# A change to a kernel

A Trainium2 kernel in Tile. Each change is traced through the code before it is run; then its result is given, and at the end why.

## The reference

~~~python
import numpy as np
import jax
import jax.numpy as jnp
def _softmax(x, axis=-1):
    return jax.nn.softmax(x, axis=axis)
def _gelu(x):
    return jax.nn.gelu(x, approximate=True)
def _silu(x):
    return jax.nn.silu(x)
def _sigmoid(x):
    return jax.nn.sigmoid(x)
def _layernorm(x, axis=-1, eps=1e-05):
    m = jnp.mean(x, axis=axis, keepdims=True)
    v = jnp.var(x, axis=axis, keepdims=True)
    return (x - m) / jnp.sqrt(v + eps)
def _scatter_add(tgt, idx, src, axis=0):
    return tgt.at[idx].add(src)
def _segment_sum(src, seg, n):
    return jax.ops.segment_sum(src, seg, n)
kernel_name = 'mk_cond_resid_d1_seqx_r2_4806c4'
def setup_inputs(seed: int=0):
    np.random.seed(seed)
    _w = jnp.asarray
    def _rec_inputs():
        import jax
        import jax.numpy as jnp
        _rk = jax.random.key(seed)
        x = 0.000341 + 1 * jax.random.normal(jax.random.fold_in(_rk, 1), (4, 1024, 512), jnp.float32)
        _lenS = 1024 - jax.random.randint(jax.random.fold_in(_rk, 7), (4,), 0, max(1, 1024 // 4) + 1, jnp.int32)
        _lenS2 = 1024 - jax.random.randint(jax.random.fold_in(_rk, 8), (4,), 0, max(1, 1024 // 4) + 1, jnp.int32)
        cond_512 = -0.003599 + 1.01223 * jax.random.normal(jax.random.fold_in(_rk, 11), (4, 256), jnp.float32)
        return (x, cond_512)
    x, cond_512 = _rec_inputs()
    def _L0_cond_setup():
        import jax, jax.numpy as jnp
        import numpy as np
        B, L, D = (8, 1024, 512)
        key = jax.random.key(seed)
        k0, k1, k2, k3 = jax.random.split(key, 4)
        hidden0 = jax.random.normal(k0, (B, D // 2), dtype=jnp.float32)
        hidden1 = jax.random.normal(k1, (B, D // 2), dtype=jnp.float32)
        x = jax.random.normal(k2, (B, L, D), dtype=jnp.float32)
        W = jax.random.normal(k3, (3 * D, D), dtype=jnp.float32) * (1.0 / np.sqrt(3 * D))
        b = jnp.zeros((D,), dtype=jnp.float32)
        return {'hidden0': hidden0, 'hidden1': hidden1, 'x': x, 'W': W, 'b': b}
    _L0_cond_all = _L0_cond_setup()
    _L0_cond_in = {k: v for k, v in _L0_cond_all.items() if k in ('W', 'b')}
    del _L0_cond_all
    return {'x': x, 'cond_512': cond_512, 'L0_cond_W': _L0_cond_in['W'], 'L0_cond_b': _L0_cond_in['b']}
def reference(x, cond_512, L0_cond_W, L0_cond_b):
    import jax
    import jax.numpy as jnp
    def _L0_cond_ref(hidden0, hidden1, x, W, b):
        import jax, jax.numpy as jnp
        import numpy as np
        B, L, D = (8, 1024, 512)
        hidden = jnp.concatenate([hidden0, hidden1], axis=-1)
        x_mean = jnp.mean(x, axis=1, keepdims=True)
        ones_L = jnp.ones((1, L, 1), dtype=x.dtype)
        fused = jnp.concatenate([x, x_mean * ones_L, hidden[:, None, :] * ones_L], axis=-1)
        relation = jax.nn.relu(jnp.einsum('bld,do->blo', fused, W) + b)
        return relation
    x = x + _L0_cond_ref(cond_512, cond_512, x, L0_cond_W, L0_cond_b)
    return x
_drawn_inputs = setup_inputs
def setup_inputs(seed=0):
    import zlib
    import numpy as np
    out = dict(_drawn_inputs(seed))
    spreads = {'L0_cond_b': (0.0, 0.1)}
    factors = {}
    for name, (base, spread) in spreads.items():
        noise = np.random.default_rng([zlib.crc32(name.encode()), seed]).standard_normal(out[name].shape)
        drawn = base * np.exp(spread * noise) if base else spread * noise
        out[name] = jnp.asarray(drawn.astype(out[name].dtype))
    for name, factor in factors.items():
        out[name] = (out[name] * factor).astype(out[name].dtype)
    return out
~~~

## The kernel

This version passes the check below.

~~~python
from contextlib import ExitStack
import concourse.bass as bass
import concourse.tile as tile
from concourse import mybir
from concourse._compat import with_exitstack
from concourse.masks import make_identity
F32 = mybir.dt.float32
F32R = mybir.dt.float32r
BF16 = mybir.dt.bfloat16
AF = mybir.ActivationFunctionType
ALU = mybir.AluOpType
AX = mybir.AxisListType
PSUM = bass.MemoryType.PSUM
PE_UNITS = (0, 1, 2, 3)
WAYS = "KKKKKKKKKKKKBBBBBBIIIIIIIIIIIIII"
ORDER = """
relu X0.0 W0 W1 X0.1 X0.2 W2 W3 C fill fill fill fill fill fill y0@d T0.2 T0.3 X1.1 T0.0 T0.1 X1.0 B h0.0 V h0.1
l0.0@d wh0r@d wh0l@a wh1l@d wh1r@a Z4.0 Z4.1 wl0r@p l0.1@d fill fill fill p0.0.0 h0.2 p0.0.1 wl0l@d Z4.2 Z4.3
p0.1.0 wl1l@p y1@d T1.3 T1.0 T1.2 wl1r@d T1.1 p0.1.1 p0.0.2 h1.1 y2@d y3@d T2.2 M2 M3 h1.0 T2.1 T2.0 h1.3 p1.1.2
h0.3 l1.3@d p1.0.2 M0 M1 h1.2 p0.1.2 l1.0@d T2.3 wh2@d h2.0 p1.1.0 l0.3@d p1.0.0 wh3@a p1.0.1 wl2@d p0.2.0 h2.2
Z5.2 Z5.3 p0.3.1 wl3@p t2 t3 p1.2.0 h2.1 l0.2@d p0.3.0 l1.1@d h2.3 p0.2.2 l1.2@d p1.2.2 t1 p1.1.1 l2.1@d p0.2.1
l2.0@d p1.3.0 p1.3.2 l2.3@d p0.3.2 l2.2@d p1.2.1 y4@d y5@d y6@d y7@d T3.1 T3.3 h3.1 T3.0 ac0@p T3.2 K0@a l3.1@d
Z5.0 Z5.1 p2.3 h3.0 t0 h3.3 p2.1 ac1@p g0.0 l3.3@d p3.0 l3.0@d d0.0 p1.3.1 p3.3 Z6.2 Z6.3 K1@a p2.2 h3.2 p5.0
g0.1 l3.2@d g1.0 p3.1 d0.1 T4.0 Z6.0 Z6.1 p6.1 T4.3 p6.3 d1.0 as0 h4.0 p4.1 T4.1 to0 p3.2 g2.0 m0.0 p2.0 K3@a
m0.1 p5.2 h4.3 T4.2 p4.3 g1.1 h4.1 p5.1 d1.1 m0.2 Z7.0 Z7.1 K2@a p5.3 m0.3 h4.2 Z7.2 Z7.3 p6.0 l4.3@p l4.0@d f0
p7.3 l4.2@d g2.1 l4.1@p p6.2 fa0 p4.2 vh0 d2.0 K5@a T5.1 p4.0 p8.2 vl0 h5.1 p7.1 T5.3 K6@a l5.1@p p8.1 T5.0 h5.3
p8.0 d2.1 K4@a pb0 T5.2 p10.0 h5.0 l5.3@p bc0@a p7.2 l5.0@d Z8.2 Z8.3 h5.2 p9.2 T6.1 as1 to1 X3.0 p11.1 b0@p
Z8.0 Z8.1 m1.0 p8.3 T6.0 X5.1 b1@p p10.2 X2.1 K8@a m1.1 p9.3 h6.1 b3@p l5.2@d p11.2 r1 m1.2 p7.0 l6.1@p T6.2
p10.3 K7@a p13.2 h6.0 m1.3 b2@p p9.1 h6.2 T6.3 f1 p10.1 b5@p fa1 Z9.0 Z9.1 h6.3 p11.0 T7.1 vh1 p9.0 l6.3@p r5
p11.3 vl1 h7.1 p12.0 l6.0@d K9@a l7.1@p l6.2@d p12.2 K10@a r2 T7.3 p12.3 r0 pb1 T7.2 K11@a p13.0 F0 h7.3 p12.1
T7.0 bc1@a b4@p p15.2 h7.2 K12@d p14.3 h7.0 T8.1 as2 p14.1 to2 F2 r3 p15.0 m2.0 r4 p16.3 m2.1 r12 b7@p S2 p13.3
X3.1 m2.2 S0 p17.1 l7.3@p m2.3 Z9.2 Z9.3 p14.2 l7.0@d f2 X5.0 p17.0 F4 l7.2@d g3.0 X2.0 p13.1 fa2 F1 p17.3 T8.0
vh2 p14.0 h8.1 vl2 F5 h8.0 p15.3 K13@d r7 p16.0 T8.3 l8.1@p S5 p16.1 X4.1 K14@d pb2 S1 d3.0 p16.2 T8.2 bc2@a
p15.1 P18 l8.0@d F3 p17.2 g3.1 P19 p18.2 K17@d h8.3 d3.1 S3 p18.0 T9.1 X4.0 P22 p19.2 h8.2 l8.3@p T9.0 p19.0 r17
h9.1 p22.2 l8.2@d b10@p as3 p19.1 K15@d X6.1 T9.2 p22.0 P20 b6@p h9.0 p18.1 T9.3 h9.2 p18.3 K16@d p22.3 h9.3 F18
p19.3 P21 to3 b8@p m3.0 r10 S18 p22.1 P23 X6.0 m3.1 p20.2 r6 b11@p m3.2 p20.1 r15 r14 p23.3 m3.3 F6 p20.0 F22 f3
p21.3 l9.1@p fa3 p21.1 F19 vh3 F17 p23.1 vl3 p20.3 F7 p23.0 F20 pb3 p21.0 l9.3@p S7 bc3@a S19 p21.2 P27 S17
p23.2 F15 P25 S4 F21 r16 p27.2 F23 S21 P24 p27.1 S6 r13 l9.2@d p27.0 r8 l9.0@d P28 p27.3 F8 p25.0 F27 F16 p28.0
S8 P31r S15 P26 p25.2 X7.1 F10 p31.1r S22 p31.3r X7.0 p24.0 F12 p24.3 p25.3 b9@p S12 p31.0r p31.2r p24.2 F14 r9
p25.1 p24.1 F13 S14 p26.2 S10 F24 p26.3 F9 F25 P29 p26.0 F31r S25 P30 p29.2 S9 S31r p26.1 S27 p28.2 S20 F26 S23
p28.3 S26 P31l r11 p28.1 S24 F11 p29.1 F28 p29.3 S11 p30.0 S13 p30.3 S16 S28 p30.1 p30.2 p29.0 F30 p31.0l F29
p31.1l S30 p31.3l p31.2l S29 F31l S31l
""".split()
@with_exitstack
def kernel_body(
    ctx: ExitStack,
    tc: tile.TileContext,
    x: bass.AP,
    cond: bass.AP,
    W: bass.AP,
    b: bass.AP,
    out: bass.AP,
):
    nc = tc.nc
    B, L, D = x.shape
    H = cond.shape[1]
    P, Q, NQ = 128, 32, 4
    J = D // P
    KH = H // P
    NK = L // P
    NT = B * NK
    LAST = NT - 1
    HALF = D // 2
    S_BUFS, O_BANKS, Z_BUFS, X_SLOTS, PARKS = 14, 5, 3, 6, 12
    E = 4
    UNITS = [(0, 1), (1, 1), (2, 2), (4, 4)] + [(t, 4) for t in range(NK, NT, 4)]
    BY_PE = PE_UNITS
    X_SLOT = [2, 3, 4, 5, 0, 1, 2, 3]
    X_PARTS = {0: [(0, 1), (1, 1), (2, 2)]}
    W_SLOT, COND_SLOT = 0, 1
    big = ctx.enter_context(tc.tile_pool(name="big", bufs=1))
    banks = ctx.enter_context(tc.tile_pool(name="banks", bufs=1, space=PSUM))
    ctx.enter_context(tc.manual_schedule())
    def sb(name, shape, dtype=F32):
        return big.tile(shape, dtype, name=name)
    xs = [sb(f"x{i}", [P, 4, D]) for i in range(X_SLOTS)]
    zs = [sb(f"z{i}", [P, 4 * NQ, P]) for i in range(Z_BUFS)]
    w_hi = sb("w_hi", [P, J, D], F32R)
    w_lo = sb("w_lo", [P, J, D], F32R)
    w_mean = sb("w_mean", [P, J, D])
    his = [sb(f"hi{i}", [P, D], F32R) for i in range(S_BUFS)]
    los = [sb(f"lo{i}", [P, D], F32R) for i in range(S_BUFS)]
    parks = [sb(f"o{i}", [P, D]) for i in range(PARKS)]
    biases = [sb(f"bias{r}", [P, D]) for r in range(B)]
    wc = sb("wc", [P, KH, D])
    turned = [sb(f"xT{i}", [P, D]) for i in range(2)]
    terms = [sb(f"term{i}", [P, D]) for i in range(2)]
    conds = [sb(f"cond{i}", [P, D]) for i in range(2)]
    fold = sb("fold", [P // 2, D])
    v_acc = sb("v_acc", [P, D], F32R)
    b_sb = sb("b_sb", [P, D])
    c_sb = biases[B - 1][:Q, :H]
    ones = sb("ones", [P, P], F32R)
    warm = sb("warm", [P, P], BF16)
    cT = sb("cT", [P, KH, Q])
    sums = sb("sums", [P, B, J, 4])
    tot = sb("tot", [P, B, J])
    pre = sb("pre", [P, J, 2])
    one = sb("one", [P, 1])
    ident = terms[1][:, :P]
    ps_o = [banks.tile([P, D], F32, name=f"po{i}") for i in range(O_BANKS)]
    ps_x = [banks.tile([P, D], F32, name=f"px{i}") for i in range(2)]
    acc = banks.tile([P, D], F32, name="acc")
    nc_of = {"d": nc.vector, "a": nc.scalar, "p": nc.gpsimd}
    xv = x.rearrange("r (k p) d -> r p k d", p=P)
    ov = out.rearrange("r (k p) d -> r p k d", p=P)
    zv = x.rearrange("r (n t) (i d) -> r i t n d", t=Q, i=NQ)
    Wv = W.rearrange("(s q j e) o -> s j q e o", s=3, j=J, e=E)
    nc.vector.memset(warm, 0.0)
    nc.vector.memset(one, 1.0)
    nc.vector.memset(c_sb, 0.0)
    nc.vector.memset(sums, 0.0)
    make_identity(nc, ident)
    nc.gpsimd.memset(b_sb, 0.0)
    nc.gpsimd.memset(ones.bitcast(F32), 1.0)
    def fill():
        nc.tensor.matmul(
            acc, lhsT=warm, rhs=warm.rearrange("p (o d) -> p o d", o=1).to_broadcast([P, 4, P]),
            start=True, stop=True,
        )
    tasks = {}
    def task(name):
        def put(f):
            assert name not in tasks, name
            tasks[name] = f
        return put
    def dma(e, **kw):
        (nc.scalar if e == "a" else nc.sync).dma_start(**kw)
    def x_tile(t):
        return xs[X_SLOT[t // 4]][:, t % 4, :]
    unit_of = [u for u, (_, n) in enumerate(UNITS) for _ in range(n)]
    row_units = [[u for u, (t, _) in enumerate(UNITS) if t // NK == r] for r in range(B)]
    place, used = {}, 0
    for u, (t0, n) in enumerate(UNITS):
        for j in range(J):
            place[u, j] = (used + j * n // 4) % S_BUFS, j * n % 4 * P
        used += n
    def z_of(u):
        return (u - len(BY_PE)) % Z_BUFS
    @task("relu")
    def _(e):
        nc.scalar.activation(one, one, AF.Relu)
    for u, (t0, n) in enumerate(UNITS):
        r, k0 = divmod(t0, NK)
        if u in BY_PE:
            continue
        z = zs[z_of(u)]
        for i in range(NQ):
            @task(f"Z{u}.{i}")
            def _(e, z=z, r=r, i=i, k0=k0, n=n):
                dma(e, out=z[i * Q : (i + 1) * Q, : n * NQ], in_=zv[r, i, :, k0 * NQ : (k0 + n) * NQ, :])
    for j in range(J):
        @task(f"W{j}")
        def _(e, j=j):
            dma(e, out=xs[W_SLOT][:, j], in_=Wv[0, j])
        @task(f"M{j}")
        def _(e, j=j):
            dma(e, out=w_mean[:, j], in_=Wv[1, j])
    @task("V")
    def _(e):
        dma(
            e, out=xs[COND_SLOT].rearrange("p (s k) o -> p s k o", s=2),
            in_=W[2 * D : 3 * D].rearrange("(s p k) o -> p s k o", p=P, k=KH),
        )
    @task("C")
    def _(e):
        dma(e, out=c_sb[:B], in_=cond)
    @task("B")
    def _(e):
        dma(e, out=b_sb[0:1, :], in_=b.rearrange("(o d) -> o d", o=1))
    for g in range(NT // 4):
        for h, (i, n) in enumerate(X_PARTS.get(g, [(0, 2), (2, 2)])):
            @task(f"X{g}.{h}")
            def _(e, g=g, i=i, n=n):
                r, k = divmod(4 * g + i, NK)
                dma(e, out=xs[X_SLOT[g]][:, i : i + n], in_=xv[r, :, k : k + n, :])
    for j in range(J):
        for h, d in (("", slice(0, D)), ("l", slice(0, HALF)), ("r", slice(HALF, D))):
            @task(f"wh{j}{h}")
            def _(e, j=j, d=d):
                src, dst = xs[W_SLOT][:, j, d], w_hi[:, j, d]
                if e == "a":
                    nc.scalar.activation(dst, src, AF.Copy)
                else:
                    nc_of[e].tensor_copy(dst, src)
            @task(f"wl{j}{h}")
            def _(e, j=j, d=d):
                nc_of[e].tensor_tensor(w_lo[:, j, d], xs[W_SLOT][:, j, d], w_hi[:, j, d].bitcast(F32), ALU.subtract)
    def gathered(t):
        return parks[PARKS - 1 - t]
    for t in range(sum(UNITS[u][1] for u in BY_PE)):
        for h, js in (("", slice(0, J)), ("l", slice(0, 2)), ("r", slice(2, J))):
            @task(f"y{t}{h}")
            def _(e, t=t, js=js):
                dst = gathered(t).rearrange("p (j q e) -> p j q e", j=J, e=E)[:, js]
                src = x_tile(t).rearrange("p (q j e) -> p j q e", j=J, e=E)[:, js]
                if e == "a":
                    nc.scalar.activation(dst, src, AF.Copy)
                else:
                    nc_of[e].tensor_copy(dst, src)
    for u, (t0, n) in enumerate(UNITS):
        r = t0 // NK
        s = row_units[r].index(u)
        for j in range(J):
            buf, col = place[u, j]
            m = n * P
            if n == 1:
                xT = ps_x[u % 2][:, j * m : (j + 1) * m]
            elif n == 2:
                xT = (ps_o[4], acc)[j // 2][:, j % 2 * m : (j % 2 + 1) * m]
            elif u in BY_PE:
                xT = (*ps_x, ps_o[4], acc)[j]
            else:
                xT = (turned if j % 2 else ps_x)[j // 2]
            @task(f"T{u}.{j}")
            def _(e, u=u, j=j, t0=t0, n=n, xT=xT):
                if u in BY_PE:
                    for i in range(n):
                        v = gathered(t0 + i)[:, j * P : (j + 1) * P]
                        nc.tensor.transpose(xT[:, i * P : (i + 1) * P], v, ident)
                    return
                nc.vector.transpose(
                    xT.rearrange("p (n q e) -> p n q e", q=Q // E, e=E), zs[z_of(u)][:, : n * NQ].rearrange("p n (q j e) -> p n j q e", j=J, e=E)[:, :, j]
                )
            @task(f"h{u}.{j}")
            def _(e, r=r, j=j, s=s, xT=xT, buf=buf, col=col, m=m):
                nc.scalar.activation(
                    his[buf][:, col : col + m], xT, AF.Copy, accum_out=sums[:, r, j, s : s + 1]
                )
            @task(f"l{u}.{j}")
            def _(e, xT=xT, buf=buf, col=col, m=m):
                nc_of[e].tensor_tensor(
                    los[buf][:, col : col + m], xT, his[buf][:, col : col + m].bitcast(F32), ALU.subtract
                )
    for q in range(NQ):
        @task(f"t{q}")
        def _(e, q=q):
            nc.vector.transpose(
                cT[q * Q : (q + 1) * Q],
                c_sb.rearrange("r (q a k) -> r q k a", q=NQ, k=KH)[:, q],
            )
    for k in range(KH):
        @task(f"ac{k}")
        def _(e, k=k):
            nc_of[e].tensor_tensor(wc[:, k], xs[COND_SLOT][:, k], xs[COND_SLOT][:, KH + k], ALU.add)
    for r in range(B):
        for k in range(KH):
            @task(f"g{r}.{k}")
            def _(e, r=r, k=k):
                nc.scalar.activation(terms[k], wc[:, k], AF.Copy, scale=cT[:, k, r : r + 1])
            @task(f"d{r}.{k}")
            def _(e, r=r, k=k):
                nc.gpsimd.tensor_tensor(conds[r % 2], conds[r % 2] if k else b_sb, terms[k], ALU.add)
        @task(f"to{r}")
        def _(e, r=r, n=len(row_units[r])):
            add, v = nc.gpsimd.tensor_tensor, sums[:, r]
            if n == 4:
                add(pre, v[:, :, :2], v[:, :, 2:], ALU.add)
                v = pre
            add(tot[:, r], v[:, :, 0], v[:, :, 1], ALU.add)
            nc.gpsimd.tensor_scalar(tot[:, r], tot[:, r], 1.0 / L, None, ALU.mult)
        @task(f"as{r}")
        def _(e, r=r):
            nc.scalar.activation(acc, conds[r % 2], AF.Copy)
        for j in range(J):
            @task(f"m{r}.{j}")
            def _(e, r=r, j=j):
                nc.vector.scalar_tensor_tensor(
                    acc, w_mean[:, j, :], tot[:, r, j : j + 1], acc, ALU.mult, ALU.add
                )
        low, high = slice(0, P // 2), slice(P // 2, P)
        @task(f"f{r}")
        def _(e, low=low, high=high):
            nc.scalar.activation(fold, acc[high], AF.Copy)
        @task(f"fa{r}")
        def _(e, low=low):
            nc.vector.tensor_tensor(acc[low], acc[low], fold, ALU.add)
        @task(f"vh{r}")
        def _(e, low=low):
            nc.scalar.activation(v_acc[low], acc[low], AF.Copy)
        @task(f"vl{r}")
        def _(e, low=low, high=high):
            nc.vector.tensor_tensor(v_acc[high], acc[low], v_acc[low].bitcast(F32), ALU.subtract)
        @task(f"pb{r}")
        def _(e):
            nc.tensor.matmul(acc, lhsT=ones, rhs=v_acc, start=True, stop=True)
        @task(f"bc{r}")
        def _(e, r=r):
            nc.scalar.activation(biases[r], acc, AF.Copy)
    done = []
    def bank(t, h=0):
        return ps_o[(t + h) % O_BANKS]
    def product(t, j, n, h=None):
        u = unit_of[t]
        buf, col = place[u, j]
        a = (his, los, his)[n][buf]
        col += (t - UNITS[u][0]) * P
        m = (w_hi, w_hi, w_lo)[n][:, j]
        v = bank(t, h or 0)
        if h is not None:
            m, v = m[:, h * HALF : (h + 1) * HALF], v[:, :HALF]
        key = (t, h)
        nc.tensor.matmul(
            v, lhsT=a[:, col : col + P], rhs=m, start=WAYS[t] != "I" and key not in done,
            stop=done.count(key) == 3 * J - 1, skip_group_check=True,
        )
        done.append(key)
    for t in range(NT):
        for j in range(J):
            for n in range(3):
                @task(f"p{t}.{j}.{n}")
                def _(e, t=t, j=j, n=n):
                    product(t, j, n)
            @task(f"p{t}.{j}")
            def _(e, t=t, j=j):
                for n in range(3):
                    product(t, j, n)
            for h in range(2):
                @task(f"p{t}.{j}{'lr'[h]}")
                def _(e, t=t, j=j, h=h):
                    for n in range(3):
                        product(t, j, n, h)
    park_of = {t: i % PARKS for i, t in enumerate(t for t in range(NT) if WAYS[t] != "I")}
    for t in range(NT):
        r, k = divmod(t, NK)
        if t == LAST:
            for h in range(2):
                d = slice(h * HALF, (h + 1) * HALF)
                @task(f"P{t}{'lr'[h]}")
                def _(e, t=t, r=r, h=h, d=d):
                    nc.scalar.activation(bank(t, h)[:, :HALF], biases[r][:, d], AF.Copy)
                @task(f"F{t}{'lr'[h]}")
                def _(e, t=t, h=h, d=d):
                    nc.vector.scalar_tensor_tensor(
                        x_tile(t)[:, d], bank(t, h)[:, :HALF], 0.0, x_tile(t)[:, d], ALU.max, ALU.add
                    )
                @task(f"S{t}{'lr'[h]}")
                def _(e, t=t, r=r, k=k, d=d):
                    dma(e, out=ov[r, :, k, d], in_=x_tile(t)[:, d])
            continue
        @task(f"S{t}")
        def _(e, t=t, r=r, k=k):
            dma(e, out=ov[r, :, k, :], in_=x_tile(t))
        if WAYS[t] == "I":
            @task(f"P{t}")
            def _(e, t=t, r=r):
                nc.scalar.activation(bank(t), biases[r], AF.Copy)
            @task(f"F{t}")
            def _(e, t=t):
                nc.vector.scalar_tensor_tensor(x_tile(t), bank(t), 0.0, x_tile(t), ALU.max, ALU.add)
            continue
        o = parks[park_of[t]]
        if WAYS[t] == "K":
            @task(f"K{t}")
            def _(e, t=t, o=o):
                if e == "d":
                    nc.vector.tensor_copy(o, bank(t))
                else:
                    nc.scalar.activation(o, bank(t), AF.Copy)
            @task(f"b{t}")
            def _(e, o=o, r=r):
                nc_of[e].tensor_tensor(o, o, biases[r], ALU.add)
        else:
            @task(f"K{t}")
            def _(e, t=t, o=o, r=r):
                nc.vector.tensor_tensor(o, bank(t), biases[r], ALU.add)
        @task(f"r{t}")
        def _(e, o=o):
            nc.scalar.activation(o, o, AF.Relu)
        @task(f"F{t}")
        def _(e, t=t, o=o):
            nc.gpsimd.tensor_tensor(x_tile(t), o, x_tile(t), ALU.add)
        @task(f"G{t}")
        def _(e, t=t, o=o):
            nc.vector.scalar_tensor_tensor(x_tile(t), o, 0.0, x_tile(t), ALU.max, ALU.add)
    for name in ORDER:
        if name == "fill":
            fill()
            continue
        name, _, engine = name.partition("@")
        tasks.pop(name)(engine)
_INS = ["x", "cond_512", "L0_cond_W", "L0_cond_b"]
_OUTS = [((4, 1024, 512), "float32")]
def kernel(**inputs):
    import numpy as _np
    import concourse.bacc as _bacc
    import concourse.tile as _tile
    from concourse import mybir as _mybir
    from concourse.bass_utils import run_bass_kernel_spmd as _run
    nc = _bacc.Bacc("TRN2", target_bir_lowering=False, num_devices=1)
    arrays, args = {}, []
    for name in _INS:
        a = _np.ascontiguousarray(inputs[name])
        arrays[f"in_{name}_dram"] = a
        args.append(nc.dram_tensor(f"in_{name}_dram", a.shape, _mybir.dt.from_np(a.dtype), kind="ExternalInput").ap())
    for i, (shape, dtype) in enumerate(_OUTS):
        dt = _mybir.dt.from_np(_np.dtype(dtype))
        args.append(nc.dram_tensor(f"out_{i}_dram", shape, dt, kind="ExternalOutput").ap())
    with _tile.TileContext(nc) as tc:
        kernel_body(tc, *args)
    r = _run(nc, [arrays], core_ids=[0])
    return r.results[0]["out_0_dram"]
~~~

## The check

Each version is built for the chip and then run in the instruction-level simulator with its race detector on. The run must end, and the outputs must be finite and agree with the reference within bounds. A version can fail by a data race, a semaphore race, a deadlock, NaN or inf, wrong values, a read of memory that it has not written, or a refusal by the build. The simulator fills memory that was never written with NaN and refuses most reads of bytes that still belong to an earlier tile. Tile gives a tile its slot at its first write; tiles of one tag take their slots in the order in which the code first writes them, while other ready work may be reordered; a deadlock over slots is found when the kernel is built.

## Change 1, to the kernel above

~~~diff
--- before.py
+++ after.py
@@ -11,35 +11,34 @@
 ALU = mybir.AluOpType
 AX = mybir.AxisListType
 PSUM = bass.MemoryType.PSUM
-PE_UNITS = (0, 1, 2, 3)
-WAYS = "KKKKKKKKKKKKBBBBBBIIIIIIIIIIIIII"
+WAYS = "KKKKKKKKKKKKBBBBBBBBBBBBBBBBIIII"
 ORDER = """
-relu X0.0 W0 W1 X0.1 X0.2 W2 W3 C fill fill fill fill fill fill y0@d T0.2 T0.3 X1.1 T0.0 T0.1 X1.0 B h0.0 V h0.1
-l0.0@d wh0r@d wh0l@a wh1l@d wh1r@a Z4.0 Z4.1 wl0r@p l0.1@d fill fill fill p0.0.0 h0.2 p0.0.1 wl0l@d Z4.2 Z4.3
-p0.1.0 wl1l@p y1@d T1.3 T1.0 T1.2 wl1r@d T1.1 p0.1.1 p0.0.2 h1.1 y2@d y3@d T2.2 M2 M3 h1.0 T2.1 T2.0 h1.3 p1.1.2
-h0.3 l1.3@d p1.0.2 M0 M1 h1.2 p0.1.2 l1.0@d T2.3 wh2@d h2.0 p1.1.0 l0.3@d p1.0.0 wh3@a p1.0.1 wl2@d p0.2.0 h2.2
-Z5.2 Z5.3 p0.3.1 wl3@p t2 t3 p1.2.0 h2.1 l0.2@d p0.3.0 l1.1@d h2.3 p0.2.2 l1.2@d p1.2.2 t1 p1.1.1 l2.1@d p0.2.1
-l2.0@d p1.3.0 p1.3.2 l2.3@d p0.3.2 l2.2@d p1.2.1 y4@d y5@d y6@d y7@d T3.1 T3.3 h3.1 T3.0 ac0@p T3.2 K0@a l3.1@d
-Z5.0 Z5.1 p2.3 h3.0 t0 h3.3 p2.1 ac1@p g0.0 l3.3@d p3.0 l3.0@d d0.0 p1.3.1 p3.3 Z6.2 Z6.3 K1@a p2.2 h3.2 p5.0
-g0.1 l3.2@d g1.0 p3.1 d0.1 T4.0 Z6.0 Z6.1 p6.1 T4.3 p6.3 d1.0 as0 h4.0 p4.1 T4.1 to0 p3.2 g2.0 m0.0 p2.0 K3@a
-m0.1 p5.2 h4.3 T4.2 p4.3 g1.1 h4.1 p5.1 d1.1 m0.2 Z7.0 Z7.1 K2@a p5.3 m0.3 h4.2 Z7.2 Z7.3 p6.0 l4.3@p l4.0@d f0
-p7.3 l4.2@d g2.1 l4.1@p p6.2 fa0 p4.2 vh0 d2.0 K5@a T5.1 p4.0 p8.2 vl0 h5.1 p7.1 T5.3 K6@a l5.1@p p8.1 T5.0 h5.3
-p8.0 d2.1 K4@a pb0 T5.2 p10.0 h5.0 l5.3@p bc0@a p7.2 l5.0@d Z8.2 Z8.3 h5.2 p9.2 T6.1 as1 to1 X3.0 p11.1 b0@p
-Z8.0 Z8.1 m1.0 p8.3 T6.0 X5.1 b1@p p10.2 X2.1 K8@a m1.1 p9.3 h6.1 b3@p l5.2@d p11.2 r1 m1.2 p7.0 l6.1@p T6.2
-p10.3 K7@a p13.2 h6.0 m1.3 b2@p p9.1 h6.2 T6.3 f1 p10.1 b5@p fa1 Z9.0 Z9.1 h6.3 p11.0 T7.1 vh1 p9.0 l6.3@p r5
-p11.3 vl1 h7.1 p12.0 l6.0@d K9@a l7.1@p l6.2@d p12.2 K10@a r2 T7.3 p12.3 r0 pb1 T7.2 K11@a p13.0 F0 h7.3 p12.1
-T7.0 bc1@a b4@p p15.2 h7.2 K12@d p14.3 h7.0 T8.1 as2 p14.1 to2 F2 r3 p15.0 m2.0 r4 p16.3 m2.1 r12 b7@p S2 p13.3
-X3.1 m2.2 S0 p17.1 l7.3@p m2.3 Z9.2 Z9.3 p14.2 l7.0@d f2 X5.0 p17.0 F4 l7.2@d g3.0 X2.0 p13.1 fa2 F1 p17.3 T8.0
-vh2 p14.0 h8.1 vl2 F5 h8.0 p15.3 K13@d r7 p16.0 T8.3 l8.1@p S5 p16.1 X4.1 K14@d pb2 S1 d3.0 p16.2 T8.2 bc2@a
-p15.1 P18 l8.0@d F3 p17.2 g3.1 P19 p18.2 K17@d h8.3 d3.1 S3 p18.0 T9.1 X4.0 P22 p19.2 h8.2 l8.3@p T9.0 p19.0 r17
-h9.1 p22.2 l8.2@d b10@p as3 p19.1 K15@d X6.1 T9.2 p22.0 P20 b6@p h9.0 p18.1 T9.3 h9.2 p18.3 K16@d p22.3 h9.3 F18
-p19.3 P21 to3 b8@p m3.0 r10 S18 p22.1 P23 X6.0 m3.1 p20.2 r6 b11@p m3.2 p20.1 r15 r14 p23.3 m3.3 F6 p20.0 F22 f3
-p21.3 l9.1@p fa3 p21.1 F19 vh3 F17 p23.1 vl3 p20.3 F7 p23.0 F20 pb3 p21.0 l9.3@p S7 bc3@a S19 p21.2 P27 S17
-p23.2 F15 P25 S4 F21 r16 p27.2 F23 S21 P24 p27.1 S6 r13 l9.2@d p27.0 r8 l9.0@d P28 p27.3 F8 p25.0 F27 F16 p28.0
-S8 P31r S15 P26 p25.2 X7.1 F10 p31.1r S22 p31.3r X7.0 p24.0 F12 p24.3 p25.3 b9@p S12 p31.0r p31.2r p24.2 F14 r9
-p25.1 p24.1 F13 S14 p26.2 S10 F24 p26.3 F9 F25 P29 p26.0 F31r S25 P30 p29.2 S9 S31r p26.1 S27 p28.2 S20 F26 S23
-p28.3 S26 P31l r11 p28.1 S24 F11 p29.1 F28 p29.3 S11 p30.0 S13 p30.3 S16 S28 p30.1 p30.2 p29.0 F30 p31.0l F29
-p31.1l S30 p31.3l p31.2l S29 F31l S31l
+W0@a X0.0 fill X0.1 relu fill W1 fill W2 fill fill W3 fill Z2.0 y0.0@d fill y0.1@d y0.2@d Z2.3 fill wh0r@a Z2.1
+wh0l@d T0.2 T0.1 wl0l@d fill Z2.2 T0.0 y1.0@a y1.1@d T0.3 wl0r@p Z3.3 T1.2 h0.2 T1.0 T1.3 h0.0 l0.2@d h0.1 Z3.0
+wh1@d p0.0.2 l0.0@d T1.1 p0.1.0 h1.1 Z3.2 wh2@d p0.0.1 h1.0 l1.1@d h1.2 p0.2.0 wl1@d p1.0.2 wh3@a p1.0.0 l0.1@d
+p1.1.0 Z3.1 h1.3 l1.0@d p0.0.0 wl3@d h0.3 p1.1.1 p0.2.1 p1.3.0 wl2@p l1.2@d p0.1.2 l1.3@d p1.0.1 l0.3@d Z4.2 p0.3.2
+p1.1.2 p0.1.1 p1.3.1 T2.2 p1.2.1 T2.0 p0.2.2 Z4.1 h2.2 p0.3.1 h2.0 p1.3.2 l2.2@d p1.2.2 l2.0@d p2.2 T2.3 Z4.3 T2.1
+p3.0 h2.1 p1.2.0 h2.3 p2.0 l2.1@p Z4.0 K1@a l2.3@d p0.3.0 p3.2 K0@d C p3.1 B p2.3 V T3.2 M2 p3.3 T3.1 h3.2 p2.1 M0
+h3.1 l3.2@d p4.2 T3.3 l3.1@p K2@a p5.2 T3.0 M1 h3.3 K3@d p7.2 h3.0 l3.3@p p7.1 l3.0@d M3 p4.0 to0 p5.0 T4.3 Z5.2
+Z5.1 T4.0 p6.2 h4.3 Z5.3 t2 p4.3 T4.2 l4.3@p p4.1 t3 h4.2 T4.1 p6.1 h4.0 as0 l4.0@d p7.3 K4@a ac1@p Z5.0 t1 p5.3 t0
+l4.2@d p5.1 ac0@d p8.3 Z7.3 c0.0 K5@a h4.1 p9.2 c0.1 p9.0 l4.1@p Z6.1 m0.0 p6.3 m0.1 p9.1 Z6.3 m0.2 p8.0 m0.3 p6.0
+Z6.2 p8.2 K6@a Z6.0 f0 p8.1 fa0 p10.1 T5.1 Z7.1 vh0 p11.3 h5.1 vl0 p11.2 K8@a T5.0 Z7.0 l5.1@p p11.0 T5.2 pb0 p7.0
+T5.3 bc0@a as1 p11.1 b1@p Z8.2 h5.2 c1.0 p10.2 Z8.0 h5.0 p10.3 c1.1 b0@p h5.3 p10.0 l5.2@d K7@a Z7.2 to1 p9.3 l5.0@d
+K10@a l5.3@p m1.0 r0@a p12.1 X3.1 K9@a X0.2 p12.0 m1.1 b2@p K11@a p12.2 m1.2 X2.0 X1.1 p13.1 m1.3 b4@p r2@a p13.0
+r1@a T6.3 f1 p15.3 b3@p T6.1 h6.3 p14.0 T6.2 h6.1 fa1 F1@p p14.2 h6.2 T6.0 p15.1 vh1 l6.2@d l6.1@p S1 h6.0 p14.3
+X1.0 T7.2 p13.2 Z9.2 vl1 l6.3@p h7.2 Z8.1 p15.2 l6.0@d p14.1 Z8.3 T7.1 b6@p pb1 T7.0 p13.3 bc1@a b7@p p12.3 r6@a K14
+Z9.0 p16.3 T7.3 F0@p r7@a K12 p15.0 h7.0 l7.2@d p16.1 h7.3 F2@p K13 p19.1 as2 p17.3 S0 h7.1 c2.0 l7.3@p X5.1 p16.2
+r3@a Z9.3 K15 p16.0 Z9.1 to2 c2.1 b5@p p19.0 m2.0 X2.1 p17.1 m2.1 l7.1@p p18.0 m2.2 p20.3 b8@p m2.3 p19.3 l7.0@d f2
+p20.2 F3@p r4@a fa2 p17.2 T8.0 vh2 p19.2 F7@p S3 h8.0 vl2 p18.2 r5@a T8.3 p17.0 F4@p T8.1 h8.3 p18.3 l8.0@d F6@p pb2
+p20.1 bc2@a h8.1 p18.1 K16 F5@p S6 r8@a p20.0 K17 r14@a p21.1 T8.2 b9@p S5 T9.0 X3.0 p22.2 h8.2 S7 K18 p22.0 l8.1@p
+r9@a S2 K20 X5.0 as3 p21.0 S4 K19 r18@a F14@p p22.1 X4.1 l8.2@d h9.0 X6.0 p22.3 c3.0 F8@p p25.0 X7.1 T9.1 p21.2 X6.1
+T9.2 l8.3@p p21.3 h9.2 p23.2 K21 F9@p p25.1 X7.0 T9.3 r21@a S8 p24.1 c3.1 h9.3 b10@p X4.0 p23.1 S14 l9.0@d h9.1
+p26.2 r13@a to3 F21@d r20@a p25.2 b11@p K22 p23.3 m3.0 p25.3 l9.1@p r11@a m3.1 p27.3 r22@a m3.2 r12@a p27.2 F11@p
+m3.3 p27.0 F20@d f3 p23.0 S11 F13@p r10@a S20 fa3 p24.3 S21 vh3 p24.0 S9 F10@p S13 vl3 p24.2 l9.2@d p26.3 F12@p K23
+pb3 p26.1 bc3@a l9.3@p S12 r17@a p27.1 K24 S10 P28 p26.0 K25 r23@a p28.0 F22@d r24@a F23@d p28.1 S22 r15@a K27 P29
+S23 p28.2 F15@p P30 p28.3 P31r F18@d r27@a p29.0 S15 F17@p r16@a F28 S18 p29.2 r19@a p30.3 r25@a F19@d S17 p29.1
+F16@p K26 S19 S28 p31.1r r26@a p29.3 F27@d S16 P31l p31.3r F25@d S27 p31.0r F24@p F29 p31.2r S25 p30.2 F31r S29
+p30.1 F26@p S24 S31r p31.2l p30.0 S26 p31.1l F30 p31.3l p31.0l S30 F31l S31l
 """.split()
 @with_exitstack
 def kernel_body(
@@ -61,10 +60,11 @@
     NT = B * NK
     LAST = NT - 1
     HALF = D // 2
-    S_BUFS, O_BANKS, Z_BUFS, X_SLOTS, PARKS = 14, 5, 3, 6, 12
+    S_BUFS, O_BANKS, Z_BUFS, X_SLOTS, PARKS = 15, 5, 3, 6, 13
     E = 4
-    UNITS = [(0, 1), (1, 1), (2, 2), (4, 4)] + [(t, 4) for t in range(NK, NT, 4)]
-    BY_PE = PE_UNITS
+    UNITS = [(0, 1), (1, 1), (2, 2)] + [(t, 4) for t in range(4, NT, 4)]
+    BY_PE = (0, 1)
+    Y_PARTS = {0: [(0, 1), (1, 1), (2, 2)], 1: [(0, 2), (2, 2)]}
     X_SLOT = [2, 3, 4, 5, 0, 1, 2, 3]
     X_PARTS = {0: [(0, 1), (1, 1), (2, 2)]}
     W_SLOT, COND_SLOT = 0, 1
@@ -84,8 +84,6 @@
     biases = [sb(f"bias{r}", [P, D]) for r in range(B)]
     wc = sb("wc", [P, KH, D])
     turned = [sb(f"xT{i}", [P, D]) for i in range(2)]
-    terms = [sb(f"term{i}", [P, D]) for i in range(2)]
-    conds = [sb(f"cond{i}", [P, D]) for i in range(2)]
     fold = sb("fold", [P // 2, D])
     v_acc = sb("v_acc", [P, D], F32R)
     b_sb = sb("b_sb", [P, D])
@@ -97,7 +95,7 @@
     tot = sb("tot", [P, B, J])
     pre = sb("pre", [P, J, 2])
     one = sb("one", [P, 1])
-    ident = terms[1][:, :P]
+    ident = sb("ident", [P, P])
     ps_o = [banks.tile([P, D], F32, name=f"po{i}") for i in range(O_BANKS)]
     ps_x = [banks.tile([P, D], F32, name=f"px{i}") for i in range(2)]
     acc = banks.tile([P, D], F32, name="acc")
@@ -115,7 +113,7 @@
     nc.gpsimd.memset(ones.bitcast(F32), 1.0)
     def fill():
         nc.tensor.matmul(
-            acc, lhsT=warm, rhs=warm.rearrange("p (o d) -> p o d", o=1).to_broadcast([P, 4, P]),
+            ps_o[2], lhsT=warm, rhs=warm.rearrange("p (o d) -> p o d", o=1).to_broadcast([P, 4, P]),
             start=True, stop=True,
         )
     tasks = {}
@@ -189,29 +187,30 @@
     def gathered(t):
         return parks[PARKS - 1 - t]
     for t in range(sum(UNITS[u][1] for u in BY_PE)):
-        for h, js in (("", slice(0, J)), ("l", slice(0, 2)), ("r", slice(2, J))):
-            @task(f"y{t}{h}")
-            def _(e, t=t, js=js):
-                dst = gathered(t).rearrange("p (j q e) -> p j q e", j=J, e=E)[:, js]
-                src = x_tile(t).rearrange("p (q j e) -> p j q e", j=J, e=E)[:, js]
+        for h, (j0, n) in enumerate(Y_PARTS.get(t, [(0, J)])):
+            @task(f"y{t}.{h}")
+            def _(e, t=t, j0=j0, n=n):
+                dst = gathered(t).rearrange("p (j a e) -> p j a e", j=J, e=E)[:, j0 : j0 + n]
+                src = x_tile(t).rearrange("p (a j e) -> p j a e", j=J, e=E)[:, j0 : j0 + n]
                 if e == "a":
                     nc.scalar.activation(dst, src, AF.Copy)
                 else:
                     nc_of[e].tensor_copy(dst, src)
+    (pa, pb), (o3, o4) = ps_x, ps_o[3:5]
+    EARLY = {
+        0: [(pa, 0), (pb, 0), (o4, 0), (o4, 1)], 1: [(acc, 0), (acc, 1), (o3, 0), (o3, 1)],
+    }
     for u, (t0, n) in enumerate(UNITS):
         r = t0 // NK
         s = row_units[r].index(u)
         for j in range(J):
             buf, col = place[u, j]
             m = n * P
-            if n == 1:
-                xT = ps_x[u % 2][:, j * m : (j + 1) * m]
-            elif n == 2:
-                xT = (ps_o[4], acc)[j // 2][:, j % 2 * m : (j % 2 + 1) * m]
-            elif u in BY_PE:
-                xT = (*ps_x, ps_o[4], acc)[j]
+            if u in BY_PE:
+                v, c = EARLY[u][j]
+                xT = v[:, c * P : (c + 1) * P]
             else:
-                xT = (turned if j % 2 else ps_x)[j // 2]
+                xT = (turned if j % 2 else ps_x)[j // 2][:, :m]
             @task(f"T{u}.{j}")
             def _(e, u=u, j=j, t0=t0, n=n, xT=xT):
                 if u in BY_PE:
@@ -220,7 +219,8 @@
                         nc.tensor.transpose(xT[:, i * P : (i + 1) * P], v, ident)
                     return
                 nc.vector.transpose(
-                    xT.rearrange("p (n q e) -> p n q e", q=Q // E, e=E), zs[z_of(u)][:, : n * NQ].rearrange("p n (q j e) -> p n j q e", j=J, e=E)[:, :, j]
+                    xT.rearrange("p (n q e) -> p n q e", q=Q // E, e=E),
+                    zs[z_of(u)][:, : n * NQ].rearrange("p n (q j e) -> p n j q e", j=J, e=E)[:, :, j],
                 )
             @task(f"h{u}.{j}")
             def _(e, r=r, j=j, s=s, xT=xT, buf=buf, col=col, m=m):
@@ -244,13 +244,13 @@
         def _(e, k=k):
             nc_of[e].tensor_tensor(wc[:, k], xs[COND_SLOT][:, k], xs[COND_SLOT][:, KH + k], ALU.add)
     for r in range(B):
+        @task(f"as{r}")
+        def _(e, r=r):
+            nc.scalar.activation(acc, b_sb, AF.Copy)
         for k in range(KH):
-            @task(f"g{r}.{k}")
+            @task(f"c{r}.{k}")
             def _(e, r=r, k=k):
-                nc.scalar.activation(terms[k], wc[:, k], AF.Copy, scale=cT[:, k, r : r + 1])
-            @task(f"d{r}.{k}")
-            def _(e, r=r, k=k):
-                nc.gpsimd.tensor_tensor(conds[r % 2], conds[r % 2] if k else b_sb, terms[k], ALU.add)
+                nc.vector.scalar_tensor_tensor(acc, wc[:, k], cT[:, k, r : r + 1], acc, ALU.mult, ALU.add)
         @task(f"to{r}")
         def _(e, r=r, n=len(row_units[r])):
             add, v = nc.gpsimd.tensor_tensor, sums[:, r]
@@ -259,9 +259,6 @@
                 v = pre
             add(tot[:, r], v[:, :, 0], v[:, :, 1], ALU.add)
             nc.gpsimd.tensor_scalar(tot[:, r], tot[:, r], 1.0 / L, None, ALU.mult)
-        @task(f"as{r}")
-        def _(e, r=r):
-            nc.scalar.activation(acc, conds[r % 2], AF.Copy)
         for j in range(J):
             @task(f"m{r}.{j}")
             def _(e, r=r, j=j):
@@ -366,13 +363,16 @@
                 nc.vector.tensor_tensor(o, bank(t), biases[r], ALU.add)
         @task(f"r{t}")
         def _(e, o=o):
-            nc.scalar.activation(o, o, AF.Relu)
+            if e == "d":
+                nc.vector.tensor_scalar(o, o, 0.0, None, ALU.max)
+            else:
+                nc.scalar.activation(o, o, AF.Relu)
         @task(f"F{t}")
         def _(e, t=t, o=o):
-            nc.gpsimd.tensor_tensor(x_tile(t), o, x_tile(t), ALU.add)
-        @task(f"G{t}")
-        def _(e, t=t, o=o):
-            nc.vector.scalar_tensor_tensor(x_tile(t), o, 0.0, x_tile(t), ALU.max, ALU.add)
+            if e == "g":
+                nc.vector.scalar_tensor_tensor(x_tile(t), o, 0.0, x_tile(t), ALU.max, ALU.add)
+            else:
+                nc_of[e].tensor_tensor(x_tile(t), o, x_tile(t), ALU.add)
     for name in ORDER:
         if name == "fill":
             fill()
~~~

### Trace

1. Hunks in order.
   - `WAYS`: tiles 12..27 become B, only 28..31 stay I. `ORDER` is rewritten.
   - `S_BUFS` 15 and `PARKS` 13. `UNITS` become u0=t0, u1=t1, u2=t2..3, u3=t4..7 … u9=t28..31, with `BY_PE=(0,1)`.
   - `terms`/`conds` go and `ident` gets its own tile. `fill` writes `ps_o[2]`.
   - `y` is split by `Y_PARTS`; `EARLY` places the PE transposes in `px0`, `px1`, `po4`, `acc`, `po3`. Unit 2 moves to `nc.vector.transpose`.
   - `g`/`d` become `c`, and `as` seeds `acc` from `b_sb`.
   - `r` and `F` gain an engine choice.

2. Space per partition, in bytes. xs 49152, zs 24576, the three w tiles 24576, his+los 61440, parks 26624, biases 8192, wc 4096, turned 4096, fold, v_acc and b_sb 6144, ones 512, warm 256, cT 256, sums 256, ident 512, tot, pre and one about 100 before padding. That is about 210,790 against roughly 212,992 usable, and about 1.5 KiB below the old total. PSUM stays at 5+2+1 = 8 banks. Space closes.

3. Names. Every `name@engine` must exist once, since `tasks.pop(name)` raises otherwise. `y0.0 y0.1 y0.2` match the three parts, and `y1.0 y1.1` the two. `Z2.*` exist because u2 is outside `BY_PE`. `c0..3.0/1`, `as0..3` and all of `S0..S30`, `S31r`, `S31l` are present. The p0 entries number 12 (0.2, 1.0, 0.1, 2.0, 0.0, 2.1, 1.2, 3.2, 1.1, 2.2, 3.1, 3.0) and so do those of p1, so `3 * J - 1` is reached before `K0` and `K1`.

4. Weights and first products. Does p0.0.2 run before `w_lo[:,0]` exists? `wl0l@d` and `wl0r@p` both precede it, as does `h0.0`. p0.0.1 follows `l0.0`, p1.3.0 follows `h1.3` and `wh3@a`, p0.3.2 follows `wl3`, and p0.2.2 follows `wl2`. X4, which overwrites the W slot, comes far later. Closed.

5. PSUM scratch. u0 uses px0, px1 and po4; u1 uses acc and po3. `T2.2` into px1 follows `l0.1`, and `T2.0` into px0 follows `l0.0`. p3.0 into po3 follows `l1.2` and `l1.3`. p4.2 into po4 follows `l0.2` and `l0.3`. `as0` into acc follows `l1.0` and `l1.1`. The fills on po2 all precede p2.2, whose `start=True` overwrites. Each held value is consumed first.

6. Vector transpose for u2. m=256, n=2: the output `xT[:, :256]` is 8 blocks of 32, and the input `zs[0][:, :8]` has 8 blocks, filled by Z2.0..3 from `zv[..., 8:16]`. `place` gives slots 2 and 3 with columns 0 or 256, and `product` adds (t-2)*128. The row layout `(q e)` agrees with `Wv`. Shapes close.

7. Scratch reuse in `ORDER`. T3.2 follows l2.2, T3.1 follows `l2.1@p`, T4.3 follows `l3.3@p`, T5.3 follows l4.3, T6.3 follows l5.3, T7.0 follows l6.0, T8.0 follows l7.0, T9.3 follows `l8.3@p`. Every `l…@p` from u2 on has odd j, so xT is `turned` in SBUF. The Trainium skill's PSUM page says GpSimd cannot touch PSUM, and no even j is sent there. Z slots: Z5 (slot 0) follows all T2; Z6 follows T3; Z7 follows T4.1; Z8.2 follows T5.3; Z9.2 follows T6.0.

8. his/los slots modulo 15. u5 occupies 12, 13, 14, 0; u6 1..4; u7 5..8; u8 9..12; u9 13, 14, 0, 1. h5.3 overwrites slot 0 after all of p0. h6.3 (slot 4) follows p4.0, p5.0, p6.0, p7.0. h7.3 (slot 8) follows p8.0..p11.0. h8.3 (slot 12) follows p15.0. The tightest is h9.3 over slot 1, read by p16.0..p19.0; p17.0 stands before `T8.1`, well ahead. Closed.

9. Banks t%5. p5 follows K0, p7.2 follows K2, p8.3 follows K3, p9.2 follows K4, p12.1 follows K7, p19.1 follows K14, p20.3 follows K15, p21.1 follows K16, p26.2 follows K21, p27.3 follows K22. P28 follows K23, P29 K24, P30 K25, P31l (po1) K26, P31r (po2) K27. Each K comes after all of its tile's p entries; K12, for example, follows p12.3.

10. Seeded banks. Tiles 28..31 never use start, so they add onto the ScalarE seed only where bits are set. The PSUM page states that a matmul write sets the bits and a ScalarE write leaves them alone. The last matmuls in po3, po4, po0, po1 and po2 are t23..t27, each over all 128 partitions and 512 columns. The bits are set, so the bias is kept.

11. Parks modulo 13. Gathered tiles sit in parks 12 and 11, dead before K12 and K11. K13 follows F0, K15 follows F2, K16 F3, K20 F7, K23 F10, K24 F11, K25 F12, K26 F13, K27 F14. Chains b, r, F hold for 0..11, for example `b5@p`, `r5@a`, `F5@p`. For B tiles K adds the bias: K12 to K15 follow bc1, K16 follows bc2, K24 follows bc3.

12. Condition sum. `c` reads wc (SBUF), a `[P,1]` cT scalar and acc, so one PSUM tensor input, with an fp32 output to PSUM: legal. Order for row 0: t0..t3, ac0 and ac1, as0, c0.0, c0.1, m0.*, f0. as1 follows bc0, as2 follows bc1, as3 follows bc2. b_sb is zero outside row 0, so the sum over partitions adds b once. to0 follows h3.0, to1 h5.3, to2 h7.1, to3 h9.1; each precedes its m entries. `C` lands in biases[3], rewritten only by bc3.

13. X slots. X5 follows ac0 and ac1. X6.0 follows S0..S3, with S2 last. X7.1 follows S6 and S7; X7.0 follows S4 and S5. F4 follows X1.0, F12 X3.0, F20 X5.0. Each S follows its F: `F20@d` then S20, `F24@p` then S24. `F…@d` is a plain SBUF add with both inputs starting at partition 0.

14. Nothing was found failing. The dependencies follow trace order, so a misplaced name would give wrong values rather than a hang, and none is misplaced in the walks. The riskiest new access is h9.3 reusing slot 1 under 15 buffers, closed by p16.0..p19.0 standing earlier in `ORDER`. Close behind are the seeds of tiles 28..31, closed by t23..t27 writing whole banks. The forecast is a pass.

Verdict before the run: it passes the check (chance of passing: 91 in 100).

### Result

The version passed the check. It also gave the right result on a Trainium2 chip.

## Why change 1 passed

A near version produced NaN or inf:

~~~text
output 0 (4, 1024, 512): relative error nan (under 2e-2 is asked for); farthest at (0, 0, 0): nan for -1.9231586456298828; 2097152 of 2097152 elements are not finite
~~~

From that version to this one (the hunks that bear on the fault; 11 others are left out):

~~~diff
--- before.py
+++ after.py
@@ -12,6 +12,32 @@
 AX = mybir.AxisListType
 PSUM = bass.MemoryType.PSUM
-WAYS = "KKKKKKKKKKKKBBBBBBIIIIIIIIIIIIII"
+WAYS = "KKKKKKKKKKKKBBBBBBBBBBBBBBBBIIII"
 ORDER = """
+W0@a X0.0 fill X0.1 relu fill W1 fill W2 fill fill W3 fill Z2.0 y0.0@d fill y0.1@d y0.2@d Z2.3 fill wh0r@a Z2.1
+wh0l@d T0.2 T0.1 wl0l@d fill Z2.2 T0.0 y1.0@a y1.1@d T0.3 wl0r@p Z3.3 T1.2 h0.2 T1.0 T1.3 h0.0 l0.2@d h0.1 Z3.0
+wh1@d p0.0.2 l0.0@d T1.1 p0.1.0 h1.1 Z3.2 wh2@d p0.0.1 h1.0 l1.1@d h1.2 p0.2.0 wl1@d p1.0.2 wh3@a p1.0.0 l0.1@d
+p1.1.0 Z3.1 h1.3 l1.0@d p0.0.0 wl3@d h0.3 p1.1.1 p0.2.1 p1.3.0 wl2@p l1.2@d p0.1.2 l1.3@d p1.0.1 l0.3@d Z4.2 p0.3.2
+p1.1.2 p0.1.1 p1.3.1 T2.2 p1.2.1 T2.0 p0.2.2 Z4.1 h2.2 p0.3.1 h2.0 p1.3.2 l2.2@d p1.2.2 l2.0@d p2.2 T2.3 Z4.3 T2.1
+p3.0 h2.1 p1.2.0 h2.3 p2.0 l2.1@p Z4.0 K1@a l2.3@d p0.3.0 p3.2 K0@d C p3.1 B p2.3 V T3.2 M2 p3.3 T3.1 h3.2 p2.1 M0
+h3.1 l3.2@d p4.2 T3.3 l3.1@p K2@a p5.2 T3.0 M1 h3.3 K3@d p7.2 h3.0 l3.3@p p7.1 l3.0@d M3 p4.0 to0 p5.0 T4.3 Z5.2
+Z5.1 T4.0 p6.2 h4.3 Z5.3 t2 p4.3 T4.2 l4.3@p p4.1 t3 h4.2 T4.1 p6.1 h4.0 as0 l4.0@d p7.3 K4@a ac1@p Z5.0 t1 p5.3 t0
+l4.2@d p5.1 ac0@d p8.3 Z7.3 c0.0 K5@a h4.1 p9.2 c0.1 p9.0 l4.1@p Z6.1 m0.0 p6.3 m0.1 p9.1 Z6.3 m0.2 p8.0 m0.3 p6.0
+Z6.2 p8.2 K6@a Z6.0 f0 p8.1 fa0 p10.1 T5.1 Z7.1 vh0 p11.3 h5.1 vl0 p11.2 K8@a T5.0 Z7.0 l5.1@p p11.0 T5.2 pb0 p7.0
+T5.3 bc0@a as1 p11.1 b1@p Z8.2 h5.2 c1.0 p10.2 Z8.0 h5.0 p10.3 c1.1 b0@p h5.3 p10.0 l5.2@d K7@a Z7.2 to1 p9.3 l5.0@d
+K10@a l5.3@p m1.0 r0@a p12.1 X3.1 K9@a X0.2 p12.0 m1.1 b2@p K11@a p12.2 m1.2 X2.0 X1.1 p13.1 m1.3 b4@p r2@a p13.0
+r1@a T6.3 f1 p15.3 b3@p T6.1 h6.3 p14.0 T6.2 h6.1 fa1 F1@p p14.2 h6.2 T6.0 p15.1 vh1 l6.2@d l6.1@p S1 h6.0 p14.3
+X1.0 T7.2 p13.2 Z9.2 vl1 l6.3@p h7.2 Z8.1 p15.2 l6.0@d p14.1 Z8.3 T7.1 b6@p pb1 T7.0 p13.3 bc1@a b7@p p12.3 r6@a K14
+Z9.0 p16.3 T7.3 F0@p r7@a K12 p15.0 h7.0 l7.2@d p16.1 h7.3 F2@p K13 p19.1 as2 p17.3 S0 h7.1 c2.0 l7.3@p X5.1 p16.2
+r3@a Z9.3 K15 p16.0 Z9.1 to2 c2.1 b5@p p19.0 m2.0 X2.1 p17.1 m2.1 l7.1@p p18.0 m2.2 p20.3 b8@p m2.3 p19.3 l7.0@d f2
+p20.2 F3@p r4@a fa2 p17.2 T8.0 vh2 p19.2 F7@p S3 h8.0 vl2 p18.2 r5@a T8.3 p17.0 F4@p T8.1 h8.3 p18.3 l8.0@d F6@p pb2
+p20.1 bc2@a h8.1 p18.1 K16 F5@p S6 r8@a p20.0 K17 r14@a p21.1 T8.2 b9@p S5 T9.0 X3.0 p22.2 h8.2 S7 K18 p22.0 l8.1@p
+r9@a S2 K20 X5.0 as3 p21.0 S4 K19 r18@a F14@p p22.1 X4.1 l8.2@d h9.0 X6.0 p22.3 c3.0 F8@p p25.0 X7.1 T9.1 p21.2 X6.1
+T9.2 l8.3@p p21.3 h9.2 p23.2 K21 F9@p p25.1 X7.0 T9.3 r21@a S8 p24.1 c3.1 h9.3 b10@p X4.0 p23.1 S14 l9.0@d h9.1
+p26.2 r13@a to3 F21@d r20@a p25.2 b11@p K22 p23.3 m3.0 p25.3 l9.1@p r11@a m3.1 p27.3 r22@a m3.2 r12@a p27.2 F11@p
+m3.3 p27.0 F20@d f3 p23.0 S11 F13@p r10@a S20 fa3 p24.3 S21 vh3 p24.0 S9 F10@p S13 vl3 p24.2 l9.2@d p26.3 F12@p K23
+pb3 p26.1 bc3@a l9.3@p S12 r17@a p27.1 K24 S10 P28 p26.0 K25 r23@a p28.0 F22@d r24@a F23@d p28.1 S22 r15@a K27 P29
+S23 p28.2 F15@p P30 p28.3 P31r F18@d r27@a p29.0 S15 F17@p r16@a F28 S18 p29.2 r19@a p30.3 r25@a F19@d S17 p29.1
+F16@p K26 S19 S28 p31.1r r26@a p29.3 F27@d S16 P31l p31.3r F25@d S27 p31.0r F24@p F29 p31.2r S25 p30.2 F31r S29
+p30.1 F26@p S24 S31r p31.2l p30.0 S26 p31.1l F30 p31.3l p31.0l S30 F31l S31l
 """.split()
 @with_exitstack
~~~

The easiest break is a task that is defined but never issued. Apart from the opening memsets and `make_identity`, only the loop `for name in ORDER:`, through `fill()` and `tasks.pop(name)(engine)`, emits DMAs and compute, and nothing checks that `tasks` ends empty. The new `ORDER` keeps the version right. It names `S0` to `S30`, `S31r` and `S31l`, which are the only stores through `ov`. Each stands after its `F`, and each `F` stands after its tile's products.

In the near version nothing stands between `ORDER = """` and `""".split()`. The hunk header confirms it: 6 lines become 32, so 26 schedule lines are added and none removed. Its list is therefore empty, no task runs, and `out` is never written.

The message fits: all 2097152 = 4·1024·512 elements are not finite, and the farthest is reported at (0, 0, 0). The rule comes from the check's text: the simulator fills memory that was never written with NaN. No task body of the near version ran, so the message says nothing about the hunks inside them that are left out. What a chip would return for the near version is not run.

The trace in hindsight. The forecast was right. Step 3 decided it against the near failure: it found all the stores and the twelve products each of tiles 0 and 1.

Step 8, "The tightest is h9.3 over slot 1", is false. `h8.3` over slot 12 comes two `ORDER` lines after `p15.0`, while `h9.3` comes three lines after `p17.0`.

Step 14, "a misplaced name would give wrong values", is too narrow. A name placed before its data's first write can read memory that it has not written, which the check's text lists as a failure of its own, and omitted names gave NaN.

Step 12 gives the order for row 0 wrongly: `as0` stands before `ac1@p`, `t1`, `t0` and `ac0@d` in `ORDER`. This is harmless, because `as0` reads only `b_sb` and `c0.0` follows all of them.

The pass settles that the space of step 2 fits. The chip result supports the kept seeds of step 10.

To carry over. Where a kernel emits its work from a schedule string, check that the string is present and names every store once after its producers, because tasks left in the table raise no error here.
